# A change to a kernel

A Trainium2 kernel in Tile for eight cores. Each change is traced through the code before it is run; then its result is given, and at the end why.

## The inputs

From the reference program:

~~~python
kernel_name = 'mk_recurrent_d1_jaxref_r4_f74a61'
~~~

The reference program's inputs, by name, type and shape, before any split over the cores:

~~~text
L0_attn_x: bfloat16 [16, 512, 256]
L0_attn_W_down: bfloat16 [256, 128]
L0_attn_b_down: bfloat16 [128]
L0_attn_W_in: bfloat16 [128, 512]
L0_attn_conv_w: bfloat16 [256, 4]
L0_attn_conv_b: bfloat16 [256]
L0_attn_W_x: bfloat16 [256, 64]
L0_attn_W_dt: bfloat16 [32, 256]
L0_attn_b_dt: bfloat16 [256]
L0_attn_A_log: bfloat16 [256, 16]
L0_attn_D_skip: bfloat16 [256]
L0_attn_W_out: bfloat16 [256, 128]
L0_attn_ln_g: bfloat16 [128]
L0_attn_ln_b: bfloat16 [128]
L0_attn_W_up: bfloat16 [128, 256]
L0_attn_b_up: bfloat16 [256]
L0_ffn_gate: bfloat16 [256, 8]
L0_ffn_W1: bfloat16 [8, 256, 512]
L0_ffn_b1: bfloat16 [8, 512]
L0_ffn_W2: bfloat16 [8, 512, 256]
L0_ffn_b2: bfloat16 [8, 256]
~~~

## The kernel

This version passes the check below.

~~~python
from contextlib import ExitStack
from concourse import mybir, bass
from concourse.masks import make_identity
AF = mybir.ActivationFunctionType
Op = mybir.AluOpType
AX = mybir.AxisListType
BF = mybir.dt.bfloat16
F32 = mybir.dt.float32
ET = mybir.EngineType
D = 256
BD = 128
NST = 16
E = 8
H = 512
L = 512
NB = 2
T = NB * L
SEGS = ((0, 0, 512, 4, 512, 0), (1, 0, 384, 4, 384, 0), (1, 384, 128, 16, 130, 2))
UNITS = [(si, ng, d) for si, (_, _, _, gn, _, _) in enumerate(SEGS) for ng in range(NST // gn) for d in range(2)]
NU = len(UNITS)
ESET = "natural_log_exp_and_others"
def input_shard_spec():
    return {"L0_attn_x": (("core_a", "core_b", "hbm"), None, None)}
def kernel(tc, ins, outs):
    nc = tc.nc
    v, s, g, pe, sy = nc.vector, nc.scalar, nc.gpsimd, nc.tensor, nc.sync
    ins = {k: a[tuple(slice(None) for _ in a.shape)] for k, a in ins.items()}
    out = outs[0][:, :, :]
    P = "L0_attn_"
    xbc_d = nc.dram_tensor("xbc_d", (NB, 32, L), BF)
    gt_d = nc.dram_tensor("gt_d", (NB, E, L), BF)
    with ExitStack() as es:
        cp = es.enter_context(tc.sbuf_pool(name="const", bufs=1))
        wk = es.enter_context(tc.sbuf_pool(name="work", bufs=2))
        pp = es.enter_context(tc.psum_pool(name="ps", bufs=1))
        es.enter_context(tc.manual_schedule(engines={ET.PE, ET.Activation, ET.DVE, ET.Pool, ET.SP}))
        def mm(dtype=F32, shape=(128, 512)):
            return pp.tile(list(shape), dtype, name="mm", tag="mm", bufs=4)
        def dep(a, b):
            tc.add_manual_dep(a.ins, b.ins.name, mybir.DependencyInfo(mybir.DependencyClass.Sync, mybir.DependencyReason.DATA), reason="order")
        x_sb = cp.tile([128, 8, D], BF, name="x_sb")
        xsrc = ins[P + "x"].rearrange("b (j p) d -> p (b j) d", p=128)
        w_in = cp.tile([128, 512], BF, name="w_in")
        gate = cp.tile([128, 2, E], BF, name="gate")
        convw = wk.tile([128, 256, 4], BF, name="convw", tag="yz", bufs=1)
        w_down = cp.tile([128, 2, BD], BF, name="w_down")
        vec = cp.tile([128, 11], BF, name="vec")
        w_x = cp.tile([128, 2, 64], BF, name="w_x")
        w_dt = cp.tile([32, 256], BF, name="w_dt")
        alog = cp.tile([128, 2, NST], BF, name="alog")
        w1 = [cp.tile([128, 2, H], BF, name=f"w1_{e}") for e in range(E)]
        w2 = [cp.tile([128, 4, D], BF, name=f"w2_{e}") for e in range(E)]
        b1r = cp.tile([128, E, 128], BF, name="b1r")
        b2r = cp.tile([8, D], BF, name="b2r")
        w_out = cp.tile([128, 2, BD], BF, name="w_out")
        w_up = cp.tile([128, D], BF, name="w_up")
        w1s = ins["L0_ffn_W1"].rearrange("e (k p) h -> p e k h", p=128)
        w2s = ins["L0_ffn_W2"].rearrange("e (k p) d -> p e k d", p=128)
        def ld(o, i):
            sy.dma_start(out=o, in_=i)
        def load_expert(e):
            ld(w1[e][:], w1s[:, e])
            ld(w2[e][:], w2s[:, e])
        es.enter_context(nc.allow_non_contiguous_dma(reason="per-partition vectors"))
        for h in range(4):
            (sy if h % 2 == 0 else s).dma_start(out=x_sb[:, 2 * h:2 * h + 2, :], in_=xsrc[:, 2 * h:2 * h + 2, :])
        s.dma_start(out=w_in[:], in_=ins[P + "W_in"])
        s.dma_start(out=gate[:], in_=ins["L0_ffn_gate"].rearrange("(k p) e -> p k e", p=128))
        ld(w_down[:], ins[P + "W_down"].rearrange("(k p) m -> p k m", p=128))
        ld(vec[:, 0:1], ins[P + "b_down"].unsqueeze(1))
        ld(convw[:].rearrange("p d k -> p (d k)"), ins[P + "conv_w"].flatten().unsqueeze(0).to_broadcast([128, 1024]))
        ld(vec[:, 1:3], ins[P + "conv_b"].rearrange("(k p) -> p k", p=128))
        ld(w_x[:], ins[P + "W_x"].rearrange("(k p) m -> p k m", p=128))
        ld(w_dt[:], ins[P + "W_dt"])
        ld(vec[:, 3:5], ins[P + "b_dt"].rearrange("(k p) -> p k", p=128))
        ld(alog[:], ins[P + "A_log"].rearrange("(k p) n -> p k n", p=128))
        ld(vec[:, 5:7], ins[P + "D_skip"].rearrange("(k p) -> p k", p=128))
        b1v = ins["L0_ffn_b1"].rearrange("e (m h) -> m e h", m=4)
        for r in range(4):
            ld(b1r[32 * r:32 * r + 1], b1v[r:r + 1])
        ld(b2r[:], ins["L0_ffn_b2"])
        load_expert(0)
        load_expert(1)
        ld(vec[:, 7:8], ins[P + "ln_g"].unsqueeze(1))
        ld(vec[:, 8:9], ins[P + "ln_b"].unsqueeze(1))
        ld(vec[:, 9:11], ins[P + "b_up"].rearrange("(k p) -> p k", p=128))
        ld(w_out[:], ins[P + "W_out"].rearrange("(k p) m -> p k m", p=128))
        ld(w_up[:], ins[P + "W_up"])
        ident = cp.tile([128, 128], BF, name="ident")
        make_identity(nc, ident[:])
        ones = cp.tile([128, 512], BF, name="ones")
        eps = cp.tile([128, 1], F32, name="eps")
        mhalf = cp.tile([128, 4], F32, name="mhalf")
        hp = cp.tile([128, NB, 4 + L], BF, name="hp")
        inv128 = cp.tile([128, 128], BF, name="inv128")
        dA = [cp.tile([128, 2080], F32, name=f"dA{i}") for i in range(3)]
        junk = cp.tile([128, 1], F32, name="junk")
        v.memset(eps[:], 1e-5)
        v.memset(ones[:], 1.0)
        v.memset(mhalf[:], -0.5)
        v.memset(hp[:, :, 0:4], 0.0)
        v.memset(inv128[:], 1.0 / BD)
        for t in dA:
            v.memset(t[:, 0:2048].rearrange("p (n t) -> p n t", n=4)[:, :, 0:1], 0.0)
        s.activation(junk[:], eps[:], AF.Sqrt)
        def warm(n):
            w = mm()
            for _ in range(n):
                pe.matmul(w[:], lhsT=ones[:, 0:128], rhs=ones[:], start=True, stop=True)
        st = cp.tile([128, 8, 6], F32, name="st")
        mv = cp.tile([128, 8, 2], F32, name="mv")
        rstd = cp.tile([128, 8], F32, name="rstd")
        sd = cp.tile([128, 8], F32, name="sd")
        xn = wk.tile([128, 8, D], BF, name="xn", tag="hc", bufs=2)
        xnT = cp.tile([128, 2, T], BF, name="xnT")
        xT = wk.tile([128, 2, T], BF, name="xT", tag="hs", bufs=2)
        vecf = cp.tile([128, 11], F32, name="vecf")
        wk4 = cp.tile([128, 4, 256], BF, name="wk4")
        def transposes(src, j2):
            pt = mm(BF, (128, 2, 2, 128))
            for jj in range(2):
                for k in range(2):
                    pe.transpose(pt[:, k, jj, :], src[:, 2 * j2 + jj, 128 * k:128 * k + 128], ident[:])
            return pt
        def evac(eng, dst, j2, pt):
            o, i = dst[:, :, 256 * j2:256 * j2 + 256], pt[:].rearrange("p k j t -> p k (j t)")
            if eng is s:
                s.copy(o, i)
            else:
                v.tensor_copy(out=o, in_=i)
        def stats(*js):
            for j in js:
                v.bn_stats(out=st[:, j, :], in_=x_sb[:, j, :])
        def aggr(b):
            for j in range(4 * b, 4 * b + 4):
                v.bn_aggr(out=mv[:, j, :], in_=st[:, j, :])
        def norm(*js):
            for j in js:
                v.tensor_scalar(out=xn[:, j, :], in0=x_sb[:, j, :], scalar1=mv[:, j, 0:1], scalar2=rstd[:, j:j + 1],
                                op0=Op.subtract, op1=Op.mult)
        xc = cp.tile([128, 2, NB, L], BF, name="xc")
        zs = cp.tile([128, 2, NB, L], BF, name="zs")
        dt = cp.tile([128, 2, NB, L], BF, name="dt")
        dtx = cp.tile([128, 2, NB, L], BF, name="dtx")
        xd = cp.tile([64, NB, L], BF, name="xd")
        def down(b, eng):
            ph = mm()
            for k in range(2):
                pe.matmul(ph[:], lhsT=w_down[:, k, :], rhs=xnT[:, k, L * b:L * b + L], start=(k == 0), stop=(k == 1))
            if eng is s:
                s.activation(hp[:, b, 4:4 + L], ph[:], AF.Identity, bias=vecf[:, 0:1])
            else:
                v.tensor_scalar(out=hp[:, b, 4:4 + L], in0=ph[:], scalar1=vecf[:, 0:1], scalar2=None, op0=Op.add)
        def conv(b, d):
            pc = mm()
            for k in range(4):
                pe.matmul(pc[:], lhsT=wk4[:, k, 128 * d:128 * d + 128], rhs=hp[:, b, 1 + k:1 + k + L], start=(k == 0), stop=(k == 3))
            s.activation(xc[:, d, b, :], pc[:], AF.Silu, bias=vecf[:, 1 + d:2 + d])
        def zproj(b, d):
            pz = mm()
            pe.matmul(pz[:], lhsT=w_in[:, 256 + 128 * d:384 + 128 * d], rhs=hp[:, b, 4:4 + L], start=True, stop=True)
            s.activation(zs[:, d, b, :], pz[:], AF.Silu)
        def xproj(b):
            px = mm(F32, (64, 512))
            for d in range(2):
                pe.matmul(px[:], lhsT=w_x[:, d, :], rhs=xc[:, d, b, :], start=(d == 0), stop=(d == 1))
            v.tensor_copy(out=xd[:, b, :], in_=px[:])
            ld(xbc_d[b], xd[32:64, b, :])
        def dtproj(b):
            for d in range(2):
                pd = mm()
                pe.matmul(pd[:], lhsT=w_dt[:, 128 * d:128 * d + 128], rhs=xd[0:32, b, :], start=True, stop=True)
                s.activation(dt[:, d, b, :], pd[:], AF.Softplus, bias=vecf[:, 3 + d:4 + d])
        def dtxmul(b, d):
            v.tensor_tensor(out=dtx[:, d, b, :], in0=dt[:, d, b, :], in1=xc[:, d, b, :], op=Op.mult)
        cs = cp.tile([128, E], F32, name="cs")
        lgt = cp.tile([128, 8, E], F32, name="lgt")
        t8 = cp.tile([128, 8, E], F32, name="t8")
        u8 = cp.tile([128, 8, E], F32, name="u8")
        mx = cp.tile([128, 8, 8], F32, name="mx")
        sm = cp.tile([128, 8], F32, name="sm")
        gb = cp.tile([128, NB, 4, E], BF, name="gb")
        gbc = [cp.tile([128, E, L], BF, name=f"gbc{b}") for b in range(NB)]
        gT = cp.tile([8, NB, L], BF, name="gT")
        sel8 = cp.tile([8, 2, 128], BF, name="sel8")
        B8 = [128, 8, E]
        def logits(lg_ps, js):
            for j in js:
                for k in range(2):
                    pe.matmul(lg_ps[:, j, :], lhsT=xT[:, k, 128 * j:128 * j + 128], rhs=gate[:, k, :], start=(k == 0), stop=(k == 1))
        def gate1(lg_ps):
            v.tensor_copy(out=cs[:], in_=lg_ps[:, 8, :])
            v.tensor_tensor(out=t8[:], in0=mv[:, :, 0:1].to_broadcast(B8), in1=cs[:].unsqueeze(1).to_broadcast(B8), op=Op.mult)
            v.tensor_tensor(out=lgt[:], in0=lg_ps[:, 0:8, :], in1=t8[:], op=Op.subtract)
            v.tensor_tensor(out=lgt[:], in0=lgt[:], in1=rstd[:].unsqueeze(2).to_broadcast(B8), op=Op.mult)
            for j in range(8):
                v.max(out=mx[:, j, :], in_=lgt[:, j, :])
            v.tensor_tensor(out=t8[:], in0=lgt[:], in1=mx[:, :, 0:1].to_broadcast(B8), op=Op.subtract)
            v.tensor_tensor(out=lgt[:], in0=lgt[:], in1=mx[:, :, 1:2].to_broadcast(B8), op=Op.is_ge)
        def gate_tanh():
            s.activation(t8[:], t8[:], AF.Tanh, scale=0.5)
        def gate2():
            v.tensor_scalar(out=u8[:], in0=t8[:], scalar1=-1.0, scalar2=1.0, op0=Op.mult, op1=Op.add)
            v.reciprocal(out=u8[:], in_=u8[:])
            v.scalar_tensor_tensor(out=t8[:].rearrange("p a b -> p (a b)"), in0=t8[:].rearrange("p a b -> p (a b)"), scalar=1.0,
                                   in1=u8[:].rearrange("p a b -> p (a b)"), op0=Op.add, op1=Op.mult)
            v.reduce_sum(out=sm[:], in_=t8[:], axis=AX.X)
            v.reciprocal(out=sm[:], in_=sm[:])
            v.tensor_tensor(out=t8[:], in0=t8[:], in1=lgt[:], op=Op.mult)
            v.tensor_tensor(out=t8[:], in0=t8[:], in1=sm[:].unsqueeze(2).to_broadcast(B8), op=Op.mult)
            v.reduce_sum(out=sm[:], in_=t8[:], axis=AX.X)
            v.tensor_scalar(out=sm[:], in0=sm[:], scalar1=1e-12, scalar2=None, op0=Op.max)
            v.reciprocal(out=sm[:], in_=sm[:])
            v.tensor_tensor(out=gb[:].rearrange("p b j e -> p (b j) e"), in0=t8[:], in1=sm[:].unsqueeze(2).to_broadcast(B8), op=Op.mult)
        def gate3():
            gt_ps = mm(BF, (8, NB, L))
            for b in range(NB):
                for j in range(4):
                    pe.transpose(gt_ps[:, b, 128 * j:128 * j + 128], gb[:, b, j, :], ident[:])
            v.tensor_copy(out=gT[:], in_=gt_ps[:])
            ld(gt_d[:, :, :].rearrange("b e t -> e b t"), gT[:])
        def gate_pe(e):
            pg = mm()
            pe.matmul(pg[:], lhsT=sel8[:, e, :], rhs=gT[:, 0, :], start=True, stop=True)
            v.tensor_copy(out=gbc[0][:, e, :], in_=pg[:])
        def gate_bc(b, e0, e1):
            ld(gbc[b][:, e0:e1], gt_d[b, e0:e1].unsqueeze(0).to_broadcast([128, e1 - e0, L]))
        Am = cp.tile([128, 2, NST], F32, name="Am")
        diagD = cp.tile([128, 2, 128], BF, name="diagD")
        carry = cp.tile([128, 2, NST], BF, name="carry")
        ypsum = {}
        bcs = {}
        bxs = {}
        hts = {}
        hcs = {}
        def geo(u):
            si, ng, d = UNITS[u]
            b, t0, n, gn, w, pad = SEGS[si]
            return si, ng, d, b, t0, n, gn, w, pad
        def view(t, u):
            _, _, _, _, _, n, gn, w, pad = geo(u)
            return t[:, 0:gn * w].rearrange("p (n t) -> p n t", n=gn)
        def bcload(si, ng, which, i0=0, i1=None):
            b, t0, n, gn, w, pad = SEGS[si]
            i1 = i1 or gn
            key = (si, ng, which)
            if key not in bcs:
                bcs[key] = wk.tile([128, 2048], BF, name="bt" if which == 0 else "ct")
            o = bcs[key][:, 0:gn * n].rearrange("p (n t) -> p n t", n=gn)[:, i0:i1]
            n0 = 16 * which + ng * gn
            ld(o, xbc_d[b, n0 + i0:n0 + i1, t0:t0 + n].unsqueeze(0).to_broadcast([128, i1 - i0, n]))
        def bcview(si, ng, which):
            b, t0, n, gn, w, pad = SEGS[si]
            return bcs[(si, ng, which)][:, 0:gn * n].rearrange("p (n t) -> p n t", n=gn)
        def dazero(u):
            _, _, _, _, _, n, gn, w, pad = geo(u)
            v.memset(view(dA[u % 3], u)[:, :, 0:max(pad, 1)], 0.0)
        def exps(u, i0=0, i1=None):
            si, ng, d, b, t0, n, gn, w, pad = geo(u)
            o = view(dA[u % 3], u)
            c0 = 0 if pad else 1
            for i in range(i0, i1 or gn):
                s.activation(o[:, i, pad + c0:pad + n], dt[:, d, b, t0 + c0:t0 + n], AF.Exp, scale=Am[:, d, ng * gn + i:ng * gn + i + 1])
        def bmul(u, eng, i0=0, i1=None):
            si, ng, d, b, t0, n, gn, w, pad = geo(u)
            i1 = i1 or gn
            if i0 == 0:
                bxs[u] = wk.tile([128, 2080], BF, name="bx", bufs=3)
            eng.tensor_tensor(out=view(bxs[u], u)[:, i0:i1, pad:pad + n],
                              in0=dtx[:, d, b, t0:t0 + n].unsqueeze(1).to_broadcast([128, i1 - i0, n]),
                              in1=bcview(si, ng, 0)[:, i0:i1], op=Op.mult)
        def scan(u, i0=0, i1=None):
            si, ng, d, b, t0, n, gn, w, pad = geo(u)
            i1 = i1 or gn
            if i0 == 0:
                hts[u] = wk.tile([128, 2080], BF, name="ht")
                if pad:
                    v.tensor_copy(out=view(bxs[u], u)[:, :, 0:pad], in_=carry[:, d, :].unsqueeze(2).to_broadcast([128, NST, pad]))
            f = lambda t: t[:, i0 * w:i1 * w]
            v.tensor_tensor_scan(out=f(hts[u]), data0=f(dA[u % 3]), data1=f(bxs[u]), initial=0.0, op0=Op.mult, op1=Op.add)
        def keep(u):
            si, ng, d, b, t0, n, gn, w, pad = geo(u)
            if si == 1:
                v.tensor_copy(out=carry[:, d, ng * gn:ng * gn + gn], in_=view(hts[u], u)[:, :, n - 1])
        def cmul(u, i0=0, i1=None):
            si, ng, d, b, t0, n, gn, w, pad = geo(u)
            i1 = i1 or gn
            if i0 == 0:
                hcs[u] = wk.tile([128, 2048], BF, name="hc", tag="hc", bufs=2)
            o = hcs[u][:, 0:gn * n].rearrange("p (n t) -> p n t", n=gn)
            v.tensor_tensor(out=o[:, i0:i1], in0=view(hts[u], u)[:, i0:i1, pad:pad + n], in1=bcview(si, ng, 1)[:, i0:i1], op=Op.mult)
        def ysum(u, i0=0, i1=None):
            si, ng, d, b, t0, n, gn, w, pad = geo(u)
            i1 = i1 or gn
            if t0 == 0 and ng == 0 and i0 == 0:
                ypsum[(b, d)] = pp.tile([128, L], F32, name=f"y{d}", tag=f"y{d}")
            yp = ypsum[(b, d)][:, t0:t0 + n]
            if ng == 0 and i0 == 0:
                pe.matmul(yp, lhsT=diagD[:, d, :], rhs=xc[:, d, b, t0:t0 + n], start=True, stop=False)
            hv = hcs[u][:, 0:gn * n].rearrange("p (n t) -> p n t", n=gn)
            for i in range(i0, i1):
                pe.matmul(yp, lhsT=ident[:], rhs=hv[:, i, :], start=False, stop=(ng * gn + i == NST - 1))
        oacc = {}
        xgs = {}
        hss = {}
        rel = [None]
        def xgate(f, eng):
            b, e = f // E, f % E
            xgs[f] = wk.tile([128, 2, L], BF, name="xg")
            eng.tensor_tensor(out=xgs[f][:], in0=xnT[:, :, L * b:L * b + L],
                              in1=gbc[b][:, e, :].unsqueeze(1).to_broadcast([128, 2, L]), op=Op.mult)
        def ffn1(f):
            b, e = f // E, f % E
            hs = hss[f] = wk.tile([128, 4, L], BF, name="hs", tag="hs", bufs=2)
            ph = [mm() for _ in range(4)]
            for m in range(4):
                i = pe.matmul(ph[m][:], lhsT=b1r[32 * m:32 * m + 1, e, :], rhs=gbc[b][32 * m:32 * m + 1, e, :], start=True, stop=False)
                if rel[0] is not None:
                    dep(i, rel[0])
            for m in range(4):
                for k in range(2):
                    pe.matmul(ph[m][:], lhsT=w1[e][:, k, 128 * m:128 * m + 128], rhs=xgs[f][:, k, :], start=False, stop=(k == 1))
                rel[0] = s.activation(hs[:, m, :], ph[m][:], AF.Relu)
        def ffn2(f):
            b, e = f // E, f % E
            if e == 0:
                oacc[b] = [pp.tile([128, L], F32, name=f"oacc{dh}", tag=f"oacc{dh}") for dh in range(2)]
                for dh in range(2):
                    pe.matmul(oacc[b][dh][:], lhsT=b2r[:, 128 * dh:128 * dh + 128], rhs=gT[:, b, :], start=True, stop=False)
            for k in range(4):
                for dh in range(2):
                    pe.matmul(oacc[b][dh][:], lhsT=w2[e][:, k, 128 * dh:128 * dh + 128], rhs=hss[f][:, k, :],
                              start=False, stop=(e == E - 1 and k == 3))
        wo_c = cp.tile([128, 2, BD], BF, name="wo_c")
        wom = cp.tile([128, 2], F32, name="wom")
        wup_g = cp.tile([128, D], BF, name="wup_g")
        biasT = cp.tile([128, 2], F32, name="biasT")
        every = cp.tile([128, 8 * 4 * D], BF, name="every")
        def tail_weights():
            g.tensor_scalar(out=wup_g[:], in0=w_up[:], scalar1=vecf[:, 7:8], scalar2=None, op0=Op.mult)
            v.reduce_sum(out=wom[:], in_=w_out[:], axis=AX.X)
            v.tensor_scalar(out=wom[:], in0=wom[:], scalar1=1.0 / BD, scalar2=None, op0=Op.mult)
            for k in range(2):
                v.tensor_scalar(out=wo_c[:, k], in0=w_out[:, k], scalar1=wom[:, k:k + 1], scalar2=None, op0=Op.subtract)
            pb = mm(F32, (128, 2))
            for dh in range(2):
                pe.matmul(pb[:, dh:dh + 1], lhsT=w_up[:, 128 * dh:128 * dh + 128], rhs=vec[:, 8:9], start=True, stop=True)
            v.tensor_tensor(out=biasT[:], in0=pb[:], in1=vecf[:, 9:11], op=Op.add)
        gsT = {}
        tl = {}
        def ffn_end(b):
            gsT[b] = wk.tile([128, 2, L], BF, name="gsT", bufs=1)
            for dh in range(2):
                s.activation(gsT[b][:, dh, :], oacc[b][dh][:], AF.Silu)
            s.preload_act_table_set(ESET)
        def fin_yz(si):
            b, t0, n = SEGS[si][0:3]
            tl[si] = dict(yz=wk.tile([128, 2, L], BF, name="yz", tag="yz", bufs=1))
            for d in range(2):
                v.tensor_tensor(out=tl[si]["yz"][:, d, 0:n], in0=ypsum[(b, d)][:, t0:t0 + n], in1=zs[:, d, b, t0:t0 + n], op=Op.mult)
        def fin_out(si):
            n, t = SEGS[si][2], tl[si]
            pm = mm()
            for d in range(2):
                pe.matmul(pm[:, 0:n], lhsT=wo_c[:, d, :], rhs=t["yz"][:, d, 0:n], start=(d == 0), stop=(d == 1))
            t["mc"] = wk.tile([128, L], BF, name="mc", bufs=1)
            t["sq"] = wk.tile([128, L], BF, name="sq", bufs=1)
            s.activation(t["sq"][:, 0:n], pm[:, 0:n], AF.Square)
            s.copy(t["mc"][:, 0:n], pm[:, 0:n])
        def fin_var(si):
            n, t = SEGS[si][2], tl[si]
            pv = mm()
            pe.matmul(pv[:, 0:n], lhsT=inv128[:], rhs=t["sq"][:, 0:n], start=True, stop=True)
            rs = wk.tile([128, L], F32, name="rs", bufs=1)
            s.activation(rs[:, 0:n], pv[:, 0:n], AF.Ln, bias=eps[:])
            s.activation(rs[:, 0:n], rs[:, 0:n], AF.Exp, scale=-0.5)
            t["mcn"] = wk.tile([128, L], BF, name="mcn", bufs=1)
            v.tensor_tensor(out=t["mcn"][:, 0:n], in0=t["mc"][:, 0:n], in1=rs[:, 0:n], op=Op.mult)
        def fin_up(si):
            (b, t0, n), t = SEGS[si][0:3], tl[si]
            t["pr"] = wk.tile([128, 2, L], BF, name="pr", bufs=1)
            for dh in range(2):
                pu = mm()
                pe.matmul(pu[:, 0:n], lhsT=wup_g[:, 128 * dh:128 * dh + 128], rhs=t["mcn"][:, 0:n], start=True, stop=True)
                v.scalar_tensor_tensor(out=t["pr"][:, dh, 0:n], in0=pu[:, 0:n], scalar=biasT[:, dh:dh + 1],
                                       in1=gsT[b][:, dh, t0:t0 + n], op0=Op.add, op1=Op.mult)
        def fin_tok(si):
            (b, t0, n), t = SEGS[si][0:3], tl[si]
            t["ob"] = wk.tile([128, 4, D], BF, name="ob", bufs=1)
            nj = n // 128
            for j0 in range(0, nj, 2):
                jn = min(2, nj - j0)
                po = mm(F32, (128, 2, D))
                for j in range(j0, j0 + jn):
                    for dh in range(2):
                        c = slice(128 * dh, 128 * dh + 128)
                        pe.matmul(po[:, j - j0, c], lhsT=ident[:], rhs=x_sb[:, 4 * b + t0 // 128 + j, c], start=True, stop=False)
                        pe.matmul(po[:, j - j0, c], lhsT=t["pr"][:, dh, 128 * j:128 * j + 128], rhs=ident[:],
                                  start=False, stop=True)
                s.copy(t["ob"][:, j0:j0 + jn, :], po[:, 0:jn, :])
        def ev_view(si):
            b, t0, n = SEGS[si][0:3]
            f = n // 128 * D
            o = 8 * (t0 // 128 * D)
            return every[:, o:o + 8 * f].rearrange("p (r f) -> p r f", r=8), f
        def exchange(cc, recv, si):
            ev, f = ev_view(si)
            cc.remote_dma_broadcast_einops(ev, tl[si]["ob"][:].rearrange("p j d -> p (j d)")[:, 0:f], remote_sem=recv, repeat="R p f -> S p R f")
            cc.wait_inc(recv, 16, acquire=[ev])
        def store(si):
            b, t0, n = SEGS[si][0:3]
            ev, f = ev_view(si)
            dst = out.rearrange("(r b) t d -> b r t d", b=NB)[b][:, t0:t0 + n, :].rearrange("r (j p) d -> p r j d", p=128)
            if n == 128:
                ld(dst[:, :, 0, :], ev)
            else:
                for r in range(8):
                    ld(dst[:, r], ev[:, r, :].rearrange("p (j d) -> p j d", d=D))
        stats(0)
        warm(4)
        lg_ps = pp.tile([128, 9, E], F32, name="lg", tag="y0")
        stats(1)
        pts = [transposes(x_sb, 0)]
        evac(s, xT, 0, pts[0])
        stats(2, 3)
        pts.append(transposes(x_sb, 1))
        aggr(0)
        s.activation(sd[:, 0:4], mv[:, 0:4, 1], AF.Sqrt, bias=eps[:])
        evac(s, xT, 1, pts[1])
        s.preload_act_table_set("silu_and_others")
        stats(4)
        pts.append(transposes(x_sb, 2))
        pts.append(transposes(x_sb, 3))
        v.reciprocal(out=rstd[:, 0:4], in_=sd[:, 0:4])
        norm(0, 1, 2, 3)
        evac(s, xT, 2, pts[2])
        warm(2)
        g.tensor_copy(out=vecf[:, 0:5], in_=vec[:, 0:5])
        g.tensor_tensor(out=wk4[:], in0=w_in[:, 0:256].unsqueeze(1).to_broadcast([128, 4, 256]),
                        in1=convw[:].rearrange("p d k -> p k d"), op=Op.mult)
        pts.append(transposes(xn, 0))
        evac(s, xnT, 0, pts[4])
        pts.append(transposes(xn, 1))
        evac(v, xnT, 1, pts[5])
        down(0, s)
        evac(s, xT, 3, pts[3])
        stats(5, 6, 7)
        aggr(1)
        v.tensor_scalar(out=sd[:, 4:8], in0=mv[:, 4:8, 1], scalar1=1e-5, scalar2=None, op0=Op.add)
        g.tensor_tensor(out=rstd[:, 4:8], in0=sd[:, 4:8], in1=mhalf[:], op=Op.pow)
        zproj(0, 0)
        logits(lg_ps, range(0, 8))
        for k in range(2):
            pe.matmul(lg_ps[:, 8, :], lhsT=ones[:, 0:128], rhs=gate[:, k, :], start=(k == 0), stop=(k == 1))
        conv(0, 0)
        norm(4, 5, 6, 7)
        conv(0, 1)
        p2, p3 = transposes(xn, 2), transposes(xn, 3)
        evac(v, xnT, 2, p2)
        evac(v, xnT, 3, p3)
        gate1(lg_ps)
        xproj(0)
        for w in range(2):
            for i0 in (0, 2):
                bcload(0, 0, w, i0, i0 + 2)
        gate_tanh()
        down(1, v)
        zproj(0, 1)
        conv(1, 0)
        gate2()
        zproj(1, 0)
        conv(1, 1)
        gate3()
        gate_bc(0, 2, 4)
        dtproj(0)
        g.tensor_copy(out=sel8[:], in_=ident[0:8, 0:2].unsqueeze(2).to_broadcast([8, 2, 128]))
        for e in range(2):
            gate_pe(e)
        xproj(1)
        zproj(1, 1)
        dtxmul(0, 0)
        xgate(0, v)
        dtproj(1)
        bmul(0, v, 0, 2)
        s.preload_act_table_set(ESET)
        s.activation(Am[:], alog[:], AF.Exp)
        g.tensor_scalar(out=Am[:], in0=Am[:], scalar1=-1.0, scalar2=None, op0=Op.mult)
        g.tensor_copy(out=vecf[:, 5:11], in_=vec[:, 5:11])
        for k in range(2):
            g.tensor_scalar(out=diagD[:, k], in0=ident[:], scalar1=vecf[:, 5 + k:6 + k], scalar2=None, op0=Op.mult)
        xgate(1, g)
        load_expert(2)
        bcload(0, 1, 0)
        bcload(0, 1, 1)
        gate_bc(0, 4, 8)
        exps(0)
        dtxmul(0, 1)
        bmul(0, v, 2, 4)
        scan(0, 0, 2)
        scan(0, 2, 4)
        bmul(1, v)
        exps(1)
        dtxmul(1, 0)
        dtxmul(1, 1)
        load_expert(3)
        PAIRS = [(0, k) for k in range(4)] + [(1, k) for k in range(4)] + [(2, 0)]
        dve_us = {0: 5.6, 1: 4.3, 2: 5.7}
        pieces = []
        def mamba(u):
            if u % 2 == 0 and u // 2 + 2 < len(PAIRS):
                bcload(*PAIRS[u // 2 + 2], 0)
            if u + 2 < NU:
                if u + 2 >= 8 and (u + 2 < 11 or u + 2 >= 16):
                    dazero(u + 2)
                exps(u + 2)
                bmul(u + 2, v if u + 2 == 4 else g)
            if u > 0:
                scan(u)
                cmul(u - 1)
                keep(u)
            if u % 2 == 0 and 0 < u // 2 and u // 2 + 1 < len(PAIRS):
                bcload(*PAIRS[u // 2 + 1], 1)
        def ffn(f, ys):
            ffn1(f)
            if f + 2 < 2 * E:
                xgate(f + 2, g)
            for u in ys:
                ysum(u)
            if f > 0:
                ffn2(f - 1)
            if f + 4 < E:
                load_expert(f + 4)
            if f == 1:
                gate_bc(1, 0, 4)
                tail_weights()
            if f == 3:
                gate_bc(1, 4, 8)
        tP, tD = 0.0, 4.0
        u = f = 0
        done = []
        left = []
        while u < 16 or f < 2 * E:
            if f < 2 * E and (tP <= tD or u >= 16):
                ys = [k for k, t in left if t <= tP + 3.0]
                left = [(k, t) for k, t in left if t > tP + 3.0]
                ffn(f, ys)
                tP += 4.7 + 1.05 * len(ys)
                done += ys
                if f == E:
                    ffn_end(0)
                    tP += 0.5
                if pieces:
                    pieces.pop(0)()
                if 7 in ys:
                    pieces = [lambda: fin_yz(0), lambda: fin_out(0), lambda: fin_var(0), lambda: fin_up(0), lambda: fin_tok(0)]
                f += 1
            else:
                mamba(u)
                tD += dve_us[UNITS[u][0]]
                if u > 0:
                    left.append((u - 1, tD))
                u += 1
        for p in pieces:
            p()
        with tc.collective(replica_groups=[list(range(8))], shared_outs=[every[:]], sems=1) as cc:
            exchange(cc, cc.sems[0], 0)
        store(0)
        ffn2(2 * E - 1)
        ffn_end(1)
        cmul(15)
        for k, _ in left:
            ysum(k)
        ysum(15)
        scan(16)
        fin_yz(1)
        fin_out(1)
        fin_var(1)
        cmul(16)
        ysum(16)
        scan(17, 0, 8)
        fin_up(1)
        fin_tok(1)
        with tc.collective(replica_groups=[list(range(8))], shared_outs=[every[:]], sems=2) as cc:
            exchange(cc, cc.sems[0], 1)
            store(1)
            scan(17, 8, 16)
            cmul(17, 0, 8)
            ysum(17, 0, 8)
            cmul(17, 8, 16)
            ysum(17, 8, 16)
            fin_yz(2)
            fin_out(2)
            fin_var(2)
            fin_up(2)
            fin_tok(2)
            exchange(cc, cc.sems[1], 2)
        store(2)
~~~

## The check

Each version is built for the chip and then run in the instruction-level simulator with its race detector on. The run must end, and the outputs must be finite and agree with the reference within bounds. A version can fail by a data race, a semaphore race, a deadlock, NaN or inf, wrong values, a read of memory that it has not written, or a refusal by the build. The simulator fills memory that was never written with NaN and refuses most reads of bytes that still belong to an earlier tile. Tile gives a tile its slot at its first write; tiles of one tag take their slots in the order in which the code first writes them, while other ready work may be reordered; a deadlock over slots is found when the kernel is built. The race detector takes semaphore waits and drains, with what follows from them, as order. Queue order serves between TensorE's matmuls and transposes, except in the row-tile case below; on another engine it does not order a compute instruction's write after an earlier compute instruction's read, whatever the distance. It also counts as data races, when nothing orders them, two engines on one PSUM bank and 32-partition quadrant, reads included; two matmuls from different row tiles of one tiling mode into one bank and quadrant; and two Pool instructions in which different Q7 cores both read or both write the same 16 partitions, the cores being counted from each operand's start partition. A wait on an engine's compute instruction covers its earlier compute instructions. Most reads of SBUF or PSUM bytes last written under another tensor's name are refused, padding included.

## Change 1, to the kernel above

~~~diff
--- before.py
+++ after.py
@@ -342,6 +342,7 @@
             v.tensor_scalar(out=wom[:], in0=wom[:], scalar1=1.0 / BD, scalar2=None, op0=Op.mult)
             for k in range(2):
                 v.tensor_scalar(out=wo_c[:, k], in0=w_out[:, k], scalar1=wom[:, k:k + 1], scalar2=None, op0=Op.subtract)
+        def tail_bias():
             pb = mm(F32, (128, 2))
             for dh in range(2):
                 pe.matmul(pb[:, dh:dh + 1], lhsT=w_up[:, 128 * dh:128 * dh + 128], rhs=vec[:, 8:9], start=True, stop=True)
@@ -416,99 +417,91 @@
             else:
                 for r in range(8):
                     ld(dst[:, r], ev[:, r, :].rearrange("p (j d) -> p j d", d=D))
-        stats(0)
         warm(4)
-        lg_ps = pp.tile([128, 9, E], F32, name="lg", tag="y0")
-        stats(1)
+        stats(0, 1)
         pts = [transposes(x_sb, 0)]
-        evac(s, xT, 0, pts[0])
         stats(2, 3)
         pts.append(transposes(x_sb, 1))
+        evac(s, xT, 0, pts[0])
         aggr(0)
         s.activation(sd[:, 0:4], mv[:, 0:4, 1], AF.Sqrt, bias=eps[:])
         evac(s, xT, 1, pts[1])
-        s.preload_act_table_set("silu_and_others")
         stats(4)
+        g.tensor_tensor(out=wk4[:], in0=w_in[:, 0:256].unsqueeze(1).to_broadcast([128, 4, 256]),
+                        in1=convw[:].rearrange("p d k -> p k d"), op=Op.mult)
+        g.tensor_copy(out=vecf[:, 0:5], in_=vec[:, 0:5])
         pts.append(transposes(x_sb, 2))
-        pts.append(transposes(x_sb, 3))
         v.reciprocal(out=rstd[:, 0:4], in_=sd[:, 0:4])
         norm(0, 1, 2, 3)
-        evac(s, xT, 2, pts[2])
-        warm(2)
-        g.tensor_copy(out=vecf[:, 0:5], in_=vec[:, 0:5])
-        g.tensor_tensor(out=wk4[:], in0=w_in[:, 0:256].unsqueeze(1).to_broadcast([128, 4, 256]),
-                        in1=convw[:].rearrange("p d k -> p k d"), op=Op.mult)
+        warm(4)
         pts.append(transposes(xn, 0))
-        evac(s, xnT, 0, pts[4])
+        evac(s, xnT, 0, pts[3])
         pts.append(transposes(xn, 1))
-        evac(v, xnT, 1, pts[5])
+        evac(v, xnT, 1, pts[4])
+        warm(1)
         down(0, s)
-        evac(s, xT, 3, pts[3])
         stats(5, 6, 7)
         aggr(1)
-        v.tensor_scalar(out=sd[:, 4:8], in0=mv[:, 4:8, 1], scalar1=1e-5, scalar2=None, op0=Op.add)
-        g.tensor_tensor(out=rstd[:, 4:8], in0=sd[:, 4:8], in1=mhalf[:], op=Op.pow)
-        zproj(0, 0)
-        logits(lg_ps, range(0, 8))
+        s.activation(sd[:, 4:8], mv[:, 4:8, 1], AF.Sqrt, bias=eps[:])
+        s.preload_act_table_set("silu_and_others")
+        v.reciprocal(out=rstd[:, 4:8], in_=sd[:, 4:8])
+        for j in range(4, 8):
+            g.tensor_scalar(out=xn[:, j, :], in0=x_sb[:, j, :], scalar1=mv[:, j, 0:1], scalar2=rstd[:, j:j + 1],
+                            op0=Op.subtract, op1=Op.mult)
+        lg_ps = pp.tile([128, 9, E], F32, name="lg", tag="y0")
+        logits(lg_ps, range(0, 4))
+        pts.append(transposes(x_sb, 3))
+        evac(v, xT, 2, pts[2])
+        evac(v, xT, 3, pts[5])
+        conv(0, 0)
+        conv(0, 1)
+        logits(lg_ps, range(4, 8))
         for k in range(2):
             pe.matmul(lg_ps[:, 8, :], lhsT=ones[:, 0:128], rhs=gate[:, k, :], start=(k == 0), stop=(k == 1))
-        conv(0, 0)
-        norm(4, 5, 6, 7)
-        conv(0, 1)
-        p2, p3 = transposes(xn, 2), transposes(xn, 3)
-        evac(v, xnT, 2, p2)
-        evac(v, xnT, 3, p3)
         gate1(lg_ps)
         xproj(0)
         for w in range(2):
             for i0 in (0, 2):
                 bcload(0, 0, w, i0, i0 + 2)
         gate_tanh()
-        down(1, v)
-        zproj(0, 1)
-        conv(1, 0)
+        s.preload_act_table_set("softplus")
+        dtproj(0)
+        s.preload_act_table_set(ESET)
+        warm(4)
         gate2()
-        zproj(1, 0)
-        conv(1, 1)
-        gate3()
-        gate_bc(0, 2, 4)
-        dtproj(0)
+        dtxmul(0, 0)
+        dtxmul(0, 1)
         g.tensor_copy(out=sel8[:], in_=ident[0:8, 0:2].unsqueeze(2).to_broadcast([8, 2, 128]))
-        for e in range(2):
-            gate_pe(e)
-        xproj(1)
-        zproj(1, 1)
-        dtxmul(0, 0)
-        xgate(0, v)
-        dtproj(1)
-        bmul(0, v, 0, 2)
-        s.preload_act_table_set(ESET)
         s.activation(Am[:], alog[:], AF.Exp)
         g.tensor_scalar(out=Am[:], in0=Am[:], scalar1=-1.0, scalar2=None, op0=Op.mult)
+        gate3()
+        exps(0)
+        gate_pe(0)
+        bmul(0, v, 0, 2)
+        gate_pe(1)
+        xgate(0, v)
+        gate_bc(0, 2, 4)
+        bmul(0, v, 2, 4)
         g.tensor_copy(out=vecf[:, 5:11], in_=vec[:, 5:11])
         for k in range(2):
             g.tensor_scalar(out=diagD[:, k], in0=ident[:], scalar1=vecf[:, 5 + k:6 + k], scalar2=None, op0=Op.mult)
         xgate(1, g)
-        load_expert(2)
-        bcload(0, 1, 0)
-        bcload(0, 1, 1)
-        gate_bc(0, 4, 8)
-        exps(0)
-        dtxmul(0, 1)
-        bmul(0, v, 2, 4)
+        warm(3)
         scan(0, 0, 2)
         scan(0, 2, 4)
         bmul(1, v)
-        exps(1)
-        dtxmul(1, 0)
-        dtxmul(1, 1)
+        bcload(0, 1, 0)
+        load_expert(2)
+        bcload(0, 1, 1)
+        gate_bc(0, 4, 8)
         load_expert(3)
         PAIRS = [(0, k) for k in range(4)] + [(1, k) for k in range(4)] + [(2, 0)]
         dve_us = {0: 5.6, 1: 4.3, 2: 5.7}
-        pieces = []
         def mamba(u):
             if u % 2 == 0 and u // 2 + 2 < len(PAIRS):
                 bcload(*PAIRS[u // 2 + 2], 0)
+            if u == 0:
+                exps(1)
             if u + 2 < NU:
                 if u + 2 >= 8 and (u + 2 < 11 or u + 2 >= 16):
                     dazero(u + 2)
@@ -520,48 +513,69 @@
                 keep(u)
             if u % 2 == 0 and 0 < u // 2 and u // 2 + 1 < len(PAIRS):
                 bcload(*PAIRS[u // 2 + 1], 1)
+        def b1_norm():
+            p2, p3 = transposes(xn, 2), transposes(xn, 3)
+            evac(s, xnT, 2, p2)
+            evac(s, xnT, 3, p3)
+            down(1, s)
+        def b1_conv():
+            s.preload_act_table_set("silu_and_others")
+            for d in range(2):
+                conv(1, d)
+            for d in range(2):
+                zproj(1, d)
+            s.preload_act_table_set(ESET)
+        def b1_dt():
+            s.preload_act_table_set("softplus")
+            dtproj(1)
+            s.preload_act_table_set(ESET)
+        def b1_dtx():
+            dtxmul(1, 0)
+            dtxmul(1, 1)
+        def b0_silu():
+            s.preload_act_table_set("silu_and_others")
+            for d in range(2):
+                zproj(0, d)
+            ffn_end(0)
+        pieces = {0: [b1_norm], 1: [b1_conv], 2: [lambda: xproj(1)], 3: [b1_dt], 4: [b1_dtx, tail_weights], 5: [tail_bias]}
         def ffn(f, ys):
             ffn1(f)
             if f + 2 < 2 * E:
                 xgate(f + 2, g)
             for u in ys:
                 ysum(u)
+            for p in pieces.get(f, []):
+                p()
             if f > 0:
                 ffn2(f - 1)
+            if f == E:
+                b0_silu()
             if f + 4 < E:
                 load_expert(f + 4)
             if f == 1:
                 gate_bc(1, 0, 4)
-                tail_weights()
             if f == 3:
                 gate_bc(1, 4, 8)
-        tP, tD = 0.0, 4.0
+        tP, tD = 0.0, 4.5
         u = f = 0
-        done = []
         left = []
         while u < 16 or f < 2 * E:
             if f < 2 * E and (tP <= tD or u >= 16):
                 ys = [k for k, t in left if t <= tP + 3.0]
                 left = [(k, t) for k, t in left if t > tP + 3.0]
                 ffn(f, ys)
-                tP += 4.7 + 1.05 * len(ys)
-                done += ys
-                if f == E:
-                    ffn_end(0)
-                    tP += 0.5
-                if pieces:
-                    pieces.pop(0)()
+                tP += 4.7 + 1.05 * len(ys) + (2.0 if f < 4 else 0)
                 if 7 in ys:
-                    pieces = [lambda: fin_yz(0), lambda: fin_out(0), lambda: fin_var(0), lambda: fin_up(0), lambda: fin_tok(0)]
+                    for i, p in enumerate((fin_yz, fin_out, fin_var, fin_up, fin_tok)):
+                        pieces.setdefault(f + 1 + i, []).append(lambda p=p: p(0))
                 f += 1
             else:
                 mamba(u)
-                tD += dve_us[UNITS[u][0]]
                 if u > 0:
+                    tD += dve_us[UNITS[u][0]]
                     left.append((u - 1, tD))
                 u += 1
-        for p in pieces:
-            p()
+        assert max(pieces) < 2 * E, pieces.keys()
         with tc.collective(replica_groups=[list(range(8))], shared_outs=[every[:]], sems=1) as cc:
             exchange(cc, cc.sems[0], 0)
         store(0)
~~~

### Trace

1. The hunks in order:
 - `tail_weights` is split. The `pb` matmuls and `biasT` move to `tail_bias`.
 - Prologue: `lg_ps` (tag y0) is created later. The `x_sb` transposes and evacuations (tag mm, four slots) are reordered. The second half of `rstd` comes from an ACT `Sqrt`, and `xn` rows 4 to 7 move to Pool.
 - `zproj(0, 0)`, `zproj(0, 1)` and all batch 1 projections leave the prologue. `dtproj(0)`, `dtxmul(0, *)`, `exps(0)` and `bmul(0)` are reordered.
 - `mamba` issues `exps(1)` at u = 0.
 - New `b1_norm`, `b1_conv`, `b1_dt`, `b1_dtx` and `b0_silu`; `pieces` becomes a dict keyed by f.
 - `ffn` runs the pieces before `ffn2(f - 1)` and `b0_silu()` after it at f == E. The cost model changes: `tD` starts at 4.5, the first four ffn steps cost 2.0 more, and u = 0 adds nothing.

2. `pts` indices. The appends give x0, x1, x2, xn0, xn1, x3, so positions 0 to 5. `evac(s, xnT, 0, pts[3])`, `evac(v, xnT, 1, pts[4])`, `evac(v, xT, 2, pts[2])` and `evac(v, xT, 3, pts[5])` all match. `logits(lg_ps, range(0, 4))` reads `xT` columns 0 to 511, which evacs 0 and 1 write. Rows 4 to 7 read columns 512 to 1023, written by evacs 2 and 3 before that call.

3. mm slots. Is there a cycle while x2 waits for its late DVE evacuation? Between its write and `evac(v, xT, 2, ...)`, PE writes warm, xn0, xn1, warm and `down(0)`. If slots rotated strictly, the fourth tile after x2, `warm(1)`, would need x2's slot. That slot's release follows `reciprocal(rstd[:, 4:8])`, hence an ACT Sqrt queued behind `down(0)`'s evacuation. The earlier version decides the allocation rule: its tiles run warm, x0, x1, x2, x3, warm, xn0, xn1, `down`, so rotation would give `down` x3's slot while x3's ACT evacuation is queued after `down`'s. That version builds, so allocation takes a free slot. Here x2 holds one and three remain, each released by an earlier evacuation or unread. No cycle follows.

4. Pool normalisation. `g.tensor_scalar` reads `x_sb`, `mv` and `rstd`, all SBUF, with two fp32 pointer scalars of one dtype. The Trainium skill's VectorE page asks for equal dtypes of two such scalars on its engine, and they are equal here. Every operand starts at partition 0, so each Q7 core keeps its own 16 partitions. `rstd[:, 4:8]` is written before by DVE.

5. `lg_ps` in y0. Each `start=True` clears bits of the whole bank, but each j group of two matmuls closes before the next begins, so finished values stay. `ypsum[(0, 0)]` takes y0 only at `ysum(0)`, after `gate1` has read `lg_ps`.

6. Longer-lived `xn`, tag hc with two slots. `hcs[0]` takes the second slot and `hcs[1]` needs `xn` released. Its last readers are `transposes(xn, 2)` and `transposes(xn, 3)` in `b1_norm`, run at f = 0, before `cmul(1)` in `mamba(2)`. They depend on Pool, the prologue and `ffn1(0)` only, so this closes.

7. Batch 1 chain against readers: norm at f = 0, conv at 1, xproj at 2, dt at 3, dtx at 4. The first batch 1 unit is 8, whose `exps(8)` and `bmul(8)` come in `mamba(6)`. Batch 1 `xnT` is read by `xgate(8)` at f = 6. The loop below decides whether `mamba(6)` follows f = 4.

8. The scheduling loop by hand, state (tP, tD):
 - f0: tP = 6.7. `mamba(0)` leaves tD = 4.5; `mamba(1)` gives 10.1, left (0, 10.1).
 - f1: threshold 9.7, no ys, tP = 13.4. `mamba(2)`: tD = 15.7, left (1, 15.7).
 - f2: threshold 16.4, ys 0 and 1, tP = 22.2. `mamba(3)`: 21.3; `mamba(4)`: 26.9.
 - f3: threshold 25.2, ys 2, tP = 29.95. `mamba(5)`: 32.5.
 - f4: threshold 32.95, ys 3 and 4, tP = 36.75. `mamba(6)`: 38.1.
 - f5: threshold 39.75, ys 5, tP = 42.5. `mamba(7)`: 43.7.
 - f6: threshold 45.5, ys 6, tP = 48.25. `mamba(8)` adds 4.3: tD = 48.0, left (7, 48.0). Since 48.25 > 48.0, `mamba(9)`: 52.3.
 - f7: threshold 51.25, so ys = [7].
 `mamba(6)` does follow f4, so step 7 closes.

9. What does `if 7 in ys` register at f = 7? `pieces.setdefault(f + 1 + i, [])` puts `fin_yz` at 8, `fin_out` at 9, `fin_var` at 10, `fin_up` at 11 and `fin_tok` at 12. The highest key is 12, so the assert `max(pieces) < 2 * E` holds.

10. Who writes `zs` for batch 0 before `fin_yz(0)`? It reads `in1=zs[:, d, b, t0:t0 + n]` with b = 0, t0 = 0, n = 512. The only writer is `zproj(0, d)`, whose prologue calls are gone and which now sits in `b0_silu`. In `ffn(8)` the order is `for p in pieces.get(f, []): p()`, then `ffn2(f - 1)`, then `if f == E: b0_silu()`. Thus `fin_yz(0)` is traced before the write. `zproj(1, d)` at f = 1 writes only `zs[:, d, 1, :]`, a different part.

11. Can dependency tracking turn the order round? A read traced before a write becomes a write-after-read edge, so ACT's SiLU waits for the DVE multiply. The multiply therefore reads 2 × 512 bf16 per partition that nothing has written. `zs` lies in the const pool with its own slot and no other writer. The bytes hold the simulator's NaN fill.

12. Remaining places. `gsT[0]` is written in `b0_silu` at f = 8 and read by `fin_up` at 11. `tail_weights` (f = 4) and `tail_bias` (f = 5) precede `fin_out` (9) and `fin_up`. `oacc` of batch 0 is read by `ffn_end(0)` after `ffn2(7)` closes it, and before `ffn2(8)` at f = 9 rewrites it.

13. Weighing. The slot, index and ordering suspicions close. The read of batch 0 of `zs` ahead of its only writer is fixed by Python order and certain on every schedule. It should surface as a read of unwritten memory.

Verdict before the run: it reads memory that it has not written, or goes out of bounds (chance of passing: 3 in 100).

### Result

The version read memory that it had not written, or went out of bounds.

~~~text
concourse.bass_interp.WorkerFailure: Worker process crashed during simulation: 1 (exit code 1), 2 (exit code 1), 3 (exit code 1), 4 (exit code 1), 5 (exit code 1), 6 (exit code 1), 7 (exit code 1), 8 (exit code 1)
Worker 1 raised RuntimeError: Attempt to read data for sbuf tensor zs_196 (id: 55) accessed memory that's uninitialized
(The other workers' errors are in this exception's `raised`, and on stderr.)
~~~

## Trying a fix

Step 10 already found this fault: `zs_196` is the tile `zs`, and `fin_yz(0)`, registered at 8, reads its batch 0 part before `zproj(0, d)` in `b0_silu` writes it. A repair must put that PE work ahead of `ysum(8)`, which waits in `ffn(8)` for `fin_yz(0)` to free y0; `b1_conv` does.

~~~diff
--- before.py
+++ after.py
@@ -524,4 +524,5 @@
                 conv(1, d)
             for d in range(2):
+                zproj(0, d)
                 zproj(1, d)
             s.preload_act_table_set(ESET)
@@ -535,6 +536,4 @@
         def b0_silu():
             s.preload_act_table_set("silu_and_others")
-            for d in range(2):
-                zproj(0, d)
             ffn_end(0)
         pieces = {0: [b1_norm], 1: [b1_conv], 2: [lambda: xproj(1)], 3: [b1_dt], 4: [b1_dtx, tail_weights], 5: [tail_bias]}
~~~

At f = 1 `hp` of batch 0 and `w_in` are long ready, and the SiLU set is loaded, so both halves of `zs` are written seven ffn steps before `fin_yz(0)`. Two more mm tiles pass through that step, each freed by its own ACT read in queue order, so no slot cycle is expected. `b0_silu` still closes batch 0. What remains is a second fault that the crash hid, in the exchange or the tail, which the change barely touches. Chance of passing: 87 in 100.

The patched version passed the check.

The run confirms that `zs` for batch 0 is written before `fin_yz(0)` reads it; the patched version was not run on a chip. The patch cures the fault. The claim that `ysum(8)` waits in `ffn(8)` was not tested alone, though the loop gives tP = 54.0 there, threshold 57.0 and ys 8 and 9. Given up is the late slot of `zproj(0, d)` beside `ffn_end(0)`. Its old place in the prologue would also serve.

## Why change 1 failed

Dependencies follow traced order: without a manual dependency, a read gets an edge from a write only if that write is traced before it, and a writer traced later is made to wait for the reader. This is how Tile builds its edges, and both runs fit it: the one with the reader traced first failed, and the one with the writer traced first passed. Before the change, the prologue's `zproj(0, 0)` and `zproj(0, 1)` came ahead of the whole loop, so no step of it could read too early.

A chip would be harmed: it would multiply by whatever those SBUF bytes held, giving wrong output for batch 0 (not run).

The trace in hindsight. The forecast was right by the true cause. Steps 8 to 11 decided it, and a recount of `tP` and `tD` gives the same values. One detail of step 3 is false: its list of what PE writes before `evac(v, xT, 2, ...)` leaves out x3, since `pts.append(transposes(x_sb, 3))` also comes before that evacuation. Its conclusion stands, because only x2 waits unread for long when x3 takes a slot. Step 3 rested on an inference about free-slot allocation; that the build reached simulation settles that no slot deadlock was found, and the patched version passed as well.

To carry over. When a producer call moves into a schedule driven by a loop counter, run the loop to find the step of its first reader, then check the call order within that step.
